# Reordering and looser same-engine waits in the Vector engine's router (arg-max, payload and slot computation)

A Trainium2 kernel in raw Bass, reviewed for correctness before it was run.

## The reference

~~~python
import numpy as np
import jax
import jax.numpy as jnp
def _softmax(x, axis=-1):
    return jax.nn.softmax(x, axis=axis)
def _gelu(x):
    return jax.nn.gelu(x, approximate=True)
def _silu(x):
    return jax.nn.silu(x)
def _sigmoid(x):
    return jax.nn.sigmoid(x)
def _layernorm(x, axis=-1, eps=1e-05):
    m = jnp.mean(x, axis=axis, keepdims=True)
    v = jnp.var(x, axis=axis, keepdims=True)
    return (x - m) / jnp.sqrt(v + eps)
def _scatter_add(tgt, idx, src, axis=0):
    return tgt.at[idx].add(src)
def _segment_sum(src, seg, n):
    return jax.ops.segment_sum(src, seg, n)
kernel_name = 'mk_macaron_d1_jaxref_r8_05fe4f'
def setup_inputs(seed: int=0):
    np.random.seed(seed)
    _w = jnp.asarray
    def _L0_attn_setup():
        import jax, jax.numpy as jnp
        import numpy as np
        D_MODEL = 128
        N_HEADS = 8
        N_KV_HEADS = 4
        HEAD_DIM = D_MODEL // N_HEADS
        N_REP = N_HEADS // N_KV_HEADS
        WINDOW = 128
        SINKS = 4
        ROPE_BASE = 10000.0
        SCALE = 1.0 / np.sqrt(HEAD_DIM)
        def _trigram_dirs():
            t = np.array([[s0, s1, s2] for s0 in (1.0, -1.0) for s1 in (1.0, -1.0) for s2 in (1.0, -1.0)], dtype=np.float32)
            t = t / np.linalg.norm(t, axis=1, keepdims=True)
            return jnp.asarray(t[:N_HEADS])
        def _rope_tables(T):
            inv_freq = 1.0 / ROPE_BASE ** (jnp.arange(0, HEAD_DIM, 2, dtype=jnp.float32) / HEAD_DIM)
            freqs = jnp.arange(T, dtype=jnp.float32)[:, None] * inv_freq[None, :]
            return (jnp.cos(freqs), jnp.sin(freqs))
        def _apply_rope(t, cos, sin):
            t1, t2 = jnp.split(t, 2, axis=-1)
            c = cos[None, None, :, :]
            s = sin[None, None, :, :]
            return jnp.concatenate([t1 * c - t2 * s, t2 * c + t1 * s], axis=-1)
        key = jax.random.key(seed)
        ks = jax.random.split(key, 6)
        B, T = (2, 256)
        std = 0.02
        x = jax.random.normal(ks[0], (B, T, D_MODEL), jnp.float32)
        Wq = jax.random.normal(ks[1], (D_MODEL, N_HEADS * HEAD_DIM), jnp.float32) * std
        Wk = jax.random.normal(ks[2], (D_MODEL, N_KV_HEADS * HEAD_DIM), jnp.float32) * std
        Wv = jax.random.normal(ks[3], (D_MODEL, N_KV_HEADS * HEAD_DIM), jnp.float32) * std
        Wo = jax.random.normal(ks[4], (D_MODEL, D_MODEL), jnp.float32) * std
        head_scales = jax.random.normal(ks[5], (N_HEADS,), jnp.float32) * 0.1
        head_dirs = _trigram_dirs()
        return {'x': x, 'Wq': Wq, 'Wk': Wk, 'Wv': Wv, 'Wo': Wo, 'head_scales': head_scales, 'head_dirs': head_dirs}
    _L0_attn_in = _L0_attn_setup()
    def _L0_ffn_setup():
        import jax, jax.numpy as jnp
        import numpy as np
        import math
        D_MODEL = 128
        N_EXPERTS = 16
        D_FF = 512
        CAP_FACTOR = 1.25
        MIN_CAPACITY = 4
        def _capacity(num_tokens, num_experts):
            cap = math.floor(CAP_FACTOR * num_tokens / num_experts)
            cap += cap % 2
            return max(cap, MIN_CAPACITY)
        def _top1_router(gate_logits, capacity):
            s, e = gate_logits.shape
            probs = jax.nn.softmax(gate_logits, axis=-1)
            top1 = jnp.argmax(gate_logits, axis=-1)
            mask = jax.nn.one_hot(top1, e, dtype=jnp.int32)
            ranks = jnp.cumsum(mask, axis=0) - 1
            mask = mask * (ranks < capacity).astype(jnp.int32)
            rank1 = jnp.sum(mask * ranks, axis=-1)
            ranks_oh = jax.nn.one_hot(rank1, capacity, dtype=probs.dtype)
            weight = mask.astype(probs.dtype) * probs
            combine_weights = weight[:, :, None] * ranks_oh[:, None, :]
            sec_mask = combine_weights > 0
            return (combine_weights, sec_mask)
        key = jax.random.key(seed)
        k1, k2, k3, k4 = jax.random.split(key, 4)
        x = jax.random.normal(k1, (4, 256, D_MODEL), dtype=jnp.float32)
        gate_w = jax.random.normal(k2, (N_EXPERTS, D_MODEL), dtype=jnp.float32) * math.sqrt(0.1 / D_MODEL)
        w1 = jax.random.normal(k3, (N_EXPERTS, D_MODEL, D_FF), dtype=jnp.float32) * (1.0 / math.sqrt(D_MODEL))
        w2 = jax.random.normal(k4, (N_EXPERTS, D_FF, D_MODEL), dtype=jnp.float32) * (1.0 / math.sqrt(D_FF))
        return {'x': x, 'gate_w': gate_w, 'w1': w1, 'w2': w2}
    _L0_ffn_in = _L0_ffn_setup()
    _d = {'L0_attn_x': _L0_attn_in['x'], 'L0_attn_Wq': _L0_attn_in['Wq'], 'L0_attn_Wk': _L0_attn_in['Wk'], 'L0_attn_Wv': _L0_attn_in['Wv'], 'L0_attn_Wo': _L0_attn_in['Wo'], 'L0_attn_head_scales': _L0_attn_in['head_scales'], 'L0_attn_head_dirs': _L0_attn_in['head_dirs'], 'L0_ffn_gate_w': _L0_ffn_in['gate_w'], 'L0_ffn_w1': _L0_ffn_in['w1'], 'L0_ffn_w2': _L0_ffn_in['w2']}
    _x0 = _d['L0_attn_x']
    _d['L0_attn_x'] = jax.random.normal(jax.random.fold_in(jax.random.key(seed), 1), (8, 512, 128), dtype=_x0.dtype)
    del _x0
    return _d
def reference(L0_attn_x, L0_attn_Wq, L0_attn_Wk, L0_attn_Wv, L0_attn_Wo, L0_attn_head_scales, L0_attn_head_dirs, L0_ffn_gate_w, L0_ffn_w1, L0_ffn_w2):
    def _L0_attn_ref(x, Wq, Wk, Wv, Wo, head_scales, head_dirs):
        import jax, jax.numpy as jnp
        import numpy as np
        D_MODEL = 128
        N_HEADS = 8
        N_KV_HEADS = 4
        HEAD_DIM = D_MODEL // N_HEADS
        N_REP = N_HEADS // N_KV_HEADS
        WINDOW = 128
        SINKS = 4
        ROPE_BASE = 10000.0
        SCALE = 1.0 / np.sqrt(HEAD_DIM)
        def _trigram_dirs():
            t = np.array([[s0, s1, s2] for s0 in (1.0, -1.0) for s1 in (1.0, -1.0) for s2 in (1.0, -1.0)], dtype=np.float32)
            t = t / np.linalg.norm(t, axis=1, keepdims=True)
            return jnp.asarray(t[:N_HEADS])
        def _rope_tables(T):
            inv_freq = 1.0 / ROPE_BASE ** (jnp.arange(0, HEAD_DIM, 2, dtype=jnp.float32) / HEAD_DIM)
            freqs = jnp.arange(T, dtype=jnp.float32)[:, None] * inv_freq[None, :]
            return (jnp.cos(freqs), jnp.sin(freqs))
        def _apply_rope(t, cos, sin):
            t1, t2 = jnp.split(t, 2, axis=-1)
            c = cos[None, None, :, :]
            s = sin[None, None, :, :]
            return jnp.concatenate([t1 * c - t2 * s, t2 * c + t1 * s], axis=-1)
        B, T, C = x.shape
        q = (x @ Wq).reshape(B, T, N_HEADS, HEAD_DIM).transpose(0, 2, 1, 3)
        k = (x @ Wk).reshape(B, T, N_KV_HEADS, HEAD_DIM).transpose(0, 2, 1, 3)
        v = (x @ Wv).reshape(B, T, N_KV_HEADS, HEAD_DIM).transpose(0, 2, 1, 3)
        cos, sin = _rope_tables(T)
        q = _apply_rope(q, cos, sin)
        k = _apply_rope(k, cos, sin)
        k = jnp.repeat(k, N_REP, axis=1)
        v = jnp.repeat(v, N_REP, axis=1)
        scores = jnp.einsum('bhtd,bhsd->bhts', q, k) * SCALE
        qp = jnp.einsum('bhtd,hd->bht', q[..., :3], head_dirs)
        kp = jnp.einsum('bhsd,hd->bhs', k[..., :3], head_dirs)
        scores = scores + head_scales[None, :, None, None] * (qp[..., :, None] * kp[..., None, :])
        i = jnp.arange(T)[:, None]
        j = jnp.arange(T)[None, :]
        allowed = (j <= i) & ((j < SINKS) | (j >= i - WINDOW + 1))
        scores = jnp.where(allowed[None, None, :, :], scores, -jnp.inf)
        attn = jax.nn.softmax(scores, axis=-1)
        out = jnp.einsum('bhts,bhsd->bhtd', attn, v)
        out = out.transpose(0, 2, 1, 3).reshape(B, T, C)
        return out @ Wo
    def _L0_ffn_ref(x, gate_w, w1, w2):
        import jax, jax.numpy as jnp
        import numpy as np
        import math
        D_MODEL = 128
        N_EXPERTS = 16
        D_FF = 512
        CAP_FACTOR = 1.25
        MIN_CAPACITY = 4
        def _capacity(num_tokens, num_experts):
            cap = math.floor(CAP_FACTOR * num_tokens / num_experts)
            cap += cap % 2
            return max(cap, MIN_CAPACITY)
        def _top1_router(gate_logits, capacity):
            s, e = gate_logits.shape
            probs = jax.nn.softmax(gate_logits, axis=-1)
            top1 = jnp.argmax(gate_logits, axis=-1)
            mask = jax.nn.one_hot(top1, e, dtype=jnp.int32)
            ranks = jnp.cumsum(mask, axis=0) - 1
            mask = mask * (ranks < capacity).astype(jnp.int32)
            rank1 = jnp.sum(mask * ranks, axis=-1)
            ranks_oh = jax.nn.one_hot(rank1, capacity, dtype=probs.dtype)
            weight = mask.astype(probs.dtype) * probs
            combine_weights = weight[:, :, None] * ranks_oh[:, None, :]
            sec_mask = combine_weights > 0
            return (combine_weights, sec_mask)
        tokens = x.reshape(-1, D_MODEL)
        s = tokens.shape[0]
        capacity = _capacity(s, N_EXPERTS)
        gate_logits = tokens.astype(jnp.float32) @ gate_w.T
        combine_weights, sec_mask = _top1_router(gate_logits, capacity)
        dispatch = jnp.einsum('sec,sd->ecd', sec_mask.astype(tokens.dtype), tokens)
        h = jax.nn.gelu(jnp.einsum('ecd,edf->ecf', dispatch, w1))
        expert_out = jnp.einsum('ecf,efd->ecd', h, w2)
        out = jnp.einsum('sec,ecd->sd', combine_weights.astype(tokens.dtype), expert_out)
        return out.reshape(x.shape)
    x = L0_attn_x
    x = x + 0.5 * _L0_ffn_ref(_layernorm(x, axis=-1), L0_ffn_gate_w, L0_ffn_w1, L0_ffn_w2)
    x = x + _L0_attn_ref(_layernorm(x, axis=-1), L0_attn_Wq, L0_attn_Wk, L0_attn_Wv, L0_attn_Wo, L0_attn_head_scales, L0_attn_head_dirs)
    x = x + 0.5 * _L0_ffn_ref(_layernorm(x, axis=-1), L0_ffn_gate_w, L0_ffn_w1, L0_ffn_w2)
    return x
_drawn_inputs = setup_inputs
def setup_inputs(seed=0):
    import zlib
    import numpy as np
    out = dict(_drawn_inputs(seed))
    spreads = {}
    factors = {'L0_attn_Wq': 8.0,
     'L0_attn_Wk': 8.0,
     'L0_attn_Wv': 8.0,
     'L0_attn_Wo': 8.0,
     'L0_attn_head_scales': 8.0,
     'L0_attn_head_dirs': 8.0}
    for name, (base, spread) in spreads.items():
        noise = np.random.default_rng([zlib.crc32(name.encode()), seed]).standard_normal(out[name].shape)
        drawn = base * np.exp(spread * noise) if base else spread * noise
        out[name] = jnp.asarray(drawn.astype(out[name].dtype))
    for name, factor in factors.items():
        out[name] = (out[name] * factor).astype(out[name].dtype)
    return out
~~~

## The kernel before

This version passed the check below.

Parts that the change does not touch are left out, as marked.

~~~python
from contextlib import ExitStack
import numpy as np
import concourse.bass as bass
from concourse import mybir
F32 = mybir.dt.float32
BF16 = mybir.dt.bfloat16
I32 = mybir.dt.int32
ALU = mybir.AluOpType
ACT = mybir.ActivationFunctionType
X = mybir.AxisListType.X
P = 128
B, T, D = 8, 512, 128
TOKENS = B * T
TILES = TOKENS // P
TB = T // P
H, KV, HD = 8, 4, 16
G = H // KV
SINKS = 4
E, FF = 16, 512
CAP = 320
PAIRS = E // 2
HALF = P // 2
PC = 2 * CAP // P
FC = FF // P
ROW = D + 4
MEAN, RSTD, WEIGHT, TOKEN = D, D + 1, D + 2, D + 3
NOWHERE = 8000.0
EPS = 1e-5
SCALE = 0.25
MASKED = -1e30
Q_PARTS = (0, 0, 0, 1, 1, 2)
K_PARTS = (1, 0, 2, 0, 1, 0)
NP = len(Q_PARTS)
KR = NP * HD
MR = KV * 3
DG = KV * HD
def constants():
    p = np.arange(P)
    q = np.arange(P)
    f, cols = {}, {}
    def add(name, a):
        a = np.ascontiguousarray(a, np.float32).reshape(P, -1)
        f[name] = a
        cols[name] = a.shape[1]
    add("ident", np.eye(P))
    inv_freq = (np.float32(1.0) / np.float32(10000.0) ** (np.arange(0, HD, 2, dtype=np.float32) / np.float32(HD))).astype(np.float32)
    pos = (np.arange(TB)[None, :] * P + p[:, None]).astype(np.float32)
    ang = (pos[:, :, None] * inv_freq[None, None, :]).astype(np.float32)
    cos, sin = np.cos(ang), np.sin(ang)
    add("cos", np.concatenate([cos, cos], -1))
    add("sin", np.concatenate([-sin, sin], -1))
    add("descend", np.broadcast_to(E - np.arange(E), (P, E)))
    add("base", np.broadcast_to(np.arange(E) * CAP - 1, (P, E)))
    add("token", np.arange(TB)[None, :] * P + p[:, None])
    add("nhalf", np.full((P, TB), -0.5))
    row = np.arange(P)[:, None]
    head = np.arange(KV)[:, None] * G + np.arange(G)[None, :]
    own_head = (row // SINKS)[:, :, None, None, None] == head.T[None, :, None, :, None]
    add("own_head", np.broadcast_to(own_head, (P, G, 2, KV, HD)))
    add("repeat", (np.arange(H * SINKS)[None, :] % SINKS) == row)
    h, hc = {}, {}
    def addh(name, a):
        h[name] = np.ascontiguousarray(a, np.float32).reshape(P, -1)
        hc[name] = h[name].shape[1]
    addh("identb", np.eye(P))
    prev = np.where(p[None, :] > q[:, None], 0.0, MASKED)
    own = np.where(p[None, :] <= q[:, None], 0.0, MASKED)
    addh("window", np.concatenate([prev, own], 1))
    addh("turned_window", np.concatenate([prev.T, own.T], 1))
    addh("sink1", np.where(np.arange(SINKS)[None, :] <= q[:, None], 0.0, MASKED))
    addh("upto", p[:, None] <= p[None, :])
    addh("ones", np.ones((P, P)))
    at, ath, o = {}, {}, 0
# ... lines 74 to 85 left out
    bf16 = mybir.dt.np(BF16)
    return (np.concatenate(list(f.values()), 1), at, np.concatenate(list(h.values()), 1).astype(bf16), ath,
            rows.astype(bf16), fresh)
class Count:
    def __init__(self, sem):
        self.sem, self.base, self.local, self.turn = sem, 0, 0, None
    def enter(self, turn, per):
        self.base, self.local, self.turn, self.per = self.value(), 0, turn, per
    def leave(self, turns):
        assert self.local == self.per, (self.sem, self.local, self.per)
        self.base, self.local, self.turn = self.base + turns * self.per, 0, None
    def value(self):
        at = self.base + self.local
        return at if self.turn is None else self.turn * self.per + at
    def up(self):
        self.local += 1
        return self.value()
class Bank:
    def __init__(self):
        self.last = None
    def take(self, eng, i, sem, reads, wait=lambda eng, s, value: eng.wait_ge(s, value)):
        if self.last is not None:
            s, value, at = self.last
            v = value(at if isinstance(at, int) == isinstance(i, int) else i - 1)
            if not isinstance(v, int) or v > 0:
                wait(eng, s, v)
        self.last = (sem, reads, i)
    def drain(self, eng, i):
        s, value, at = self.last
        eng.wait_ge(s, value(at if isinstance(at, int) else i - 1))
def macaron(nc, x, Wq, Wk, Wv, Wo, head_scales, head_dirs, gate_w, w1, w2, out):
    cf, at, ch, ath, kr_ones, fresh_rows = constants()
# ... lines 118 to 122 left out
    slots_d = [nc.dram_tensor(f"slots{i}", (E * CAP, ROW), F32, kind="Internal").ap() for i in range(2)]
    x1_d = nc.dram_tensor("x1", (TOKENS, D), F32, kind="Internal").ap()
# ... lines 125 to 132 left out
    with ctx:
        def sb(name, shape, dt=F32):
            return ctx.enter_context(nc.sbuf_tensor(name, shape, dt))
        def sem(name):
            return ctx.enter_context(nc.semaphore(name))
        cft = sb("cft", [P, cf.shape[1]])
        cht = sb("cht", [P, ch.shape[1]], BF16)
        tab = {k: cft[:, a:b] for k, (a, b) in at.items()}
        tab16 = {k: cht[:, a:b] for k, (a, b) in ath.items()}
        ident, identb = tab["ident"], tab16["identb"]
        cos4 = tab["cos"].rearrange("p (t d) -> p t d", t=TB)
        sin4 = tab["sin"].rearrange("p (t d) -> p t d", t=TB)
        fresh = sb("fresh", [P, PC, ROW])
        wqkv = sb("wqkv", [P, 2 * D])
# ... lines 147 to 160 left out
        xnT = sb("xnT", [P, TB, P])
        lmax = sb("lmax", [P, TB])
        ldiff = sb("ldiff", [P, TB, E])
        lexp = sb("lexp", [P, TB, E])
        lsum = sb("lsum", [P, TB])
        cand = sb("cand", [P, TB, E])
        first = sb("first", [P, TB])
        onehot = sb("onehot", [P, TB, E], BF16)
        place = sb("place", [P, TB, E])
        base = sb("base", [P, E])
        slot = sb("slot", [P, TB])
        limit = sb("limit", [P, TB])
        valid = sb("valid", [P, TB])
        tok_now = sb("tok_now", [P, TB])
# ... lines 175 to 179 left out
        enT = sb("enT", [P, PC, P])
        hT = [sb(f"hT{i}", [P, FC, CAP]) for i in range(2)]
        yT = sb("yT", [P, PC, P])
        yrow = [sb(f"yrow{i}", [P, PC, D]) for i in range(2)]
# ... lines 184 to 222 left out
        sc = [ctx.enter_context(nc.psum_tensor(f"sc{i}", [P, 2, 512], F32)) for i in range(2)]
        b4, b5, b6, b7 = (ctx.enter_context(nc.psum_tensor(f"b{i}", [P, 512], F32)) for i in (4, 5, 6, 7))
        hid = [sc[0][:, 0, 0:CAP], sc[0][:, 1, 0:CAP], sc[1][:, 0, 0:CAP], sc[1][:, 1, 0:CAP]]
        yps = [b6[:, 0:CAP], b7[:, 0:CAP]]
        b4h = b4[:, :].bitcast(BF16)
        b6h = b6[:, :].bitcast(BF16)
# ... lines 229 to 238 left out
        out_written = sem("out_written")
        vec_chain = sem("vec_chain")
        pool_chain = sem("pool_chain")
        gw_turned = sem("gw_turned")
# ... lines 243 to 250 left out
        r_logits = sem("r_logits")
        r_diff = sem("r_diff")
        r_exp = sem("r_exp")
        r_onehot = sem("r_onehot")
        r_rank = sem("r_rank")
        r_based = sem("r_based")
# ... lines 257 to 307 left out
        N_WEIGHTS = 7
        ST = TB - 1
        def wait(eng, s, value):
            if not isinstance(value, int) or value > 0:
                eng.wait_ge(s, value)
        def wait_apart(eng, s, value):
            if isinstance(value, int):
                return wait(eng, s, value)
            value = eng.to_reg(value)
            eng.wait_ge(tables_in, 48)
            eng.wait_ge(s, value)
        def has(i, n):
            return not isinstance(i, int) or 0 <= i < n
        def sweep(eng, step, start, lo, hi, stop, counts=()):
            for i in range(start, lo):
# ... lines 323 to 343 left out
        R_LO, R_HI = 2, B - 2
        E_LO, E_HI = 1, PAIRS - 1
        E2_LO, E2_HI = 2, PAIRS - 2
        A_LO, A_HI = 2, B - 3
        def tiles(n, k):
            return xall[:, bass.ds(n, k), :]
        block = ctx.enter_context(nc.Block())
        @block.sync
        def _(sp):
# ... lines 353 to 371 left out
            sp.dma_start(dirs[:].rearrange("p h c -> p (h c)"),
                         head_dirs.rearrange("h c -> (h c)").unsqueeze(0).to_broadcast([P, H * 3])).then_inc(weights_in, 16)
            sp.dma_start(hs4[:, :], head_scales.unsqueeze(0).to_broadcast([P, H])).then_inc(weights_in, 16)
            sp.dma_start(kT[KR:KR + MR].rearrange("r k t p -> r k (t p)"), ones_d).then_inc(weights_in, 16)
            def experts(phase):
# ... lines 377 to 383 left out
                def step(p):
# ... lines 385 to 392 left out
                    if last_pair and phase == 1:
                        return
                    nxt = 0 if last_pair else p * 2 + 2
                    sp.wait_ge(e_hid, (g * 2 + 1) * FC)
# ... lines 397 to 421 left out
        def _(pe):
# ... lines 423 to 433 left out
            def r_logit(g, i, g_of):
                pe.wait_ge(r_xnT, g + 1)
                bank7.take(pe, i, r_diff, lambda i: g_of(i) + 1)
                for t in range(TB):
                    last = mm(b7[:, E * t:E * (t + 1)], xnT[:, t, :], gwT[:, :], start=(t == 0), stop=(t == TB - 1), skip_group_check=True)
                last.then_inc(r_logits, 1)
            def r_ranks(g, i, g_of):
                pe.wait_ge(r_onehot, g + 1)
                bank7.take(pe, i, r_based, lambda i: g_of(i) + 1)
                mm(b7[:, 0:TB * E], tab16["upto"], onehot[:].rearrange("p t e -> p (t e)"), start=True, stop=False, skip_group_check=True)
                for t in range(TB):
                    last = mm(b7[:, E * (t + 1):E * (TB + 1)].rearrange("p (t e) -> p t e", e=E), tab16["ones"],
                              onehot[:, t:t + 1, :].to_broadcast([P, TB - t, E]), start=False, stop=(t == TB - 1), skip_group_check=True)
                last.then_inc(r_rank, 1)
            def route_step(k, j, u):
# ... lines 449 to 455 left out
            def experts(phase):
                g0 = PAIRS * phase
                def turn_in(p):
                    g = p + g0
                    pe.wait_ge(e_xn, g + 1)
                    wait(pe, e_rows, max(g - 2, g0) if isinstance(p, int) else g - 2)
                    for c in range(PC):
                        last = turn(b4[:, P * c:P * (c + 1)] if c < 4 else b5[:, 0:P], en[:, c, :], ident)
                    last.then_inc(e_turned, 1)
                def up(p, a):
                    g = p + g0
                    pe.wait_ge(w1_in[a], (g + 1) * 16)
# ... lines 468 to 492 left out
                def step(p):
                    if has(p, PAIRS):
                        up(p, 0)
                    if has(p - 1, PAIRS):
                        down(p - 1, 1)
                    if has(p, PAIRS):
                        up(p, 1)
                    if has(p + 1, PAIRS):
                        turn_in(p + 1)
# ... lines 502 to 555 left out
            def sink_scores(t, b):
                bank7.take(pe, b, ps_diff, lambda b: b * ST + t)
                cols = b7[:, 0:H * SINKS].rearrange("p (h s) -> p h s", s=SINKS)
                if t == 1:
                    mm(cols, identb, tab16["sink1"].unsqueeze(1).to_broadcast([P, H, SINKS]), start=True, stop=False, skip_group_check=True)
                for h in range(H):
                    last = mm(cols[:, h, :], qT[0:KR, h // G, h % G, t, :], kT[0:KR, h // G, 0, 0:SINKS],
                              start=(t > 1 and h == 0), stop=(h == H - 1), skip_group_check=True)
                last.then_inc(sink_ready, 1)
            def turned_scores(n, t, h, more):
# ... lines 566 to 568 left out
                for jj in range(2):
                    j = 2 * h + jj
                    bank = sc[h][:, jj, :].rearrange("p (b g q) -> p b g q", b=2, g=G)
                    lo = 0 if t else 1
                    mm(bank[:, lo:], identb, tab16["turned_window"].rearrange("p (b q) -> p b q", b=2)[:, lo:].unsqueeze(2).to_broadcast([P, 2 - lo, G, P]),
                       start=True, stop=False, skip_group_check=True)
                    for kb in range(lo, 2):
# ... lines 576 to 587 left out
            def sink_values(b):
                bank7.take(pe, b, a_vsink, lambda b: b + 1, wait_apart)
                pe.wait_ge(v_copied, b * TB + 1)
                mm(b7[0:H * SINKS, 0:P], tab["repeat"][0:SINKS, :],
                   vaug[0:SINKS, 0, :, 0:P].rearrange("p j (u c) -> p u j c", u=2)[:, :, :, 0:HD], start=True, stop=True).then_inc(a_vs, 1)
            def values(n, t, h, bb):
# ... lines 594 to 596 left out
                pe.wait_ge(st_exp, n * 2 + h + 1)
                first = 0 if t else 1
                for j in (2 * h, 2 * h + 1):
                    for kb in range(first, 2):
                        last = mm(b5[:, 0:G * P], vcols[:, t - 1 + kb, P * j:P * (j + 1)], probs[t % 2][:, j, kb].rearrange("p g q -> p (g q)"),
                                  start=(j == 0 and kb == first), stop=(t == 0 and j == KV - 1), skip_group_check=True)
                if h == 1:
                    if t:
# ... lines 605 to 619 left out
            def project(n, b, d):
                pe.wait_ge(o_copied, n + 1)
                bank7.take(pe, b, x_added, lambda b: b * TB + d + 1)
                mm(b7[:, 0:D], oT[:, :], wo[:, :], start=True, stop=True).then_inc(wo_ready, 1)
            def step(b):
                for t in range(TB):
# ... lines 626 to 675 left out
        def _(act):
            act.wait_ge(gw_turned, 1)
            nc.scalar.copy(gwT[:, :], b6[:, 0:E]).then_inc(gw_copied, 1)
            def normalise(n0, dst, r, nb, which=range(TB)):
                for t in which:
                    ins = nc.scalar.activation(dst[:, t, :], tiles(n0 + t, 1).rearrange("p a d -> p (a d)"), ACT.Identity,
                                               scale=r[:, t:t + 1], bias=nb[:, t:t + 1])
                return ins
            def r_norm_wait(g):
                wait_apart(act, r_turned, g)
# ... lines 686 to 690 left out
            def r_exps(g):
                act.wait_ge(r_diff, g + 1)
                nc.scalar.activation(lexp[:].rearrange("p t e -> p (t e)"), ldiff[:].rearrange("p t e -> p (t e)"), ACT.Exp).then_inc(r_exp, 1)
            def route_step(k, j, u):
                if has(k + 1, B):
# ... lines 696 to 704 left out
            def experts(phase):
                g0 = PAIRS * phase
                nc.scalar.activation(ready[:, phase:phase + 1], tab["ident"][:, 0:1], ACT.Gelu_apprx_tanh)
                def gelus(p, a):
                    g = p + g0
# ... lines 710 to 738 left out
            def step(b):
                for t in range(TB):
# ... lines 741 to 766 left out
                            a_norm_wait(b + 3)
                            normalise((b + 3) * TB, an, arstd, anbias, (0, 1))
                        if h == 0 and t == 3 and has(b - 1, B):
                            r_norm_wait(b - 1 + B)
                            normalise((b - 1) * TB, xn, rstd[0], nbias, (0, 1))
                        if h == 0 and has(d, TILES):
                            act.wait_ge(k_turned, d + 1)
                            nc.scalar.copy(kT[0:KR, :, td, :], b4h[0:KR, 0:KV * P].rearrange("r (k q) -> r k q", k=KV)).then_inc(k_copied, 1)
                    if has(f, TILES):
                        act.wait_ge(o_turned, f + 1)
                        wait(act, wo_ready, f)
                        nc.scalar.copy(oT[:, :], b4[:, 0:P]).then_inc(o_copied, 1)
                    if t == 2 and has(b + 3, B):
                        if has(k, TILES):
                            ins = normalise((b + 3) * TB, an, arstd, anbias, (2, 3))
                        else:
                            a_norm_wait(b + 3)
                            ins = normalise((b + 3) * TB, an, arstd, anbias)
                        ins.then_inc(a_xn, 1)
                    if t == 3 and has(b - 1, B):
                        normalise((b - 1) * TB, xn, rstd[0], nbias, (2, 3)).then_inc(r_xn, 1)
                    if has(c, TILES):
                        act.wait_ge(nm_turned, c + 1)
                        nc.scalar.copy(qT[KR:KR + MR, :, :, tc, :].rearrange("r k g q -> r g k q"),
                                       b6h[KR:KR + MR, 0:G * P].rearrange("r (g q) -> r g q", g=G).unsqueeze(2).to_broadcast([MR, G, KV, P])).then_inc(nm_copied, 1)
                        if tc:
                            act.wait_ge(ps_diff, b * ST + tc)
                            wait(act, ps_turned, b * ST + tc - 2)
                            nc.scalar.activation(psk[tc % 2][:, :], psd[:].rearrange("p h s -> p (h s)"), ACT.Exp).then_inc(ps_exp, 1)
                    if t < 2 and has(b + 2, B):
                        qkv_copy(b + 2, t)
                    if t == 3 and has(b - 1, B):
                        r_copy(b - 1 + B)
                    if t == 3 and has(b + 3, B):
                        act.wait_ge(a_turned, b + 4)
                        wait(act, a_qkv, (b + 3) * 2)
                        nc.scalar.copy(anT[:].rearrange("p t c -> p (t c)"), b6[:, :]).then_inc(a_xnT, 1)
                    if t == 0 and has(b - 2, B):
                        wait_apart(act, scattered[0], (b - 2) * (16 * TB) + 16 * TB * 4)
                        nc.scalar.copy(pay[0][:, :, 0:D], tiles((b - 2) * TB, TB)).then_inc(r_payx, 1)
                        r_exps(b - 2 + B)
            sweep(act, step, -3, A_LO, A_HI, B + 2)
            experts(1)
        @block.vector
        def _(dve):
            v = nc.vector
            chain = Count(vec_chain)
            def link(ins, wait=wait):
                ins.then_inc(vec_chain, 1)
                wait(dve, vec_chain, chain.up())
            dve.wait_ge(tables_in, 48)
            def fresh_ranks():
                v.tensor_copy(base[:, :], tab["base"])
                link(v.tensor_copy(tok_now[:, :], tab["token"]))
            def means(n0, st, m, ve, done):
                for t in range(TB):
                    ins = v.bn_stats(st[:, t, :], tiles(n0 + t, 1).rearrange("p a d -> p (a d)"))
                link(ins, wait_apart)
                for t in range(TB):
                    ins = v.bn_aggr(m[:, t, :], st[:, t, :])
                link(ins)
                v.tensor_scalar(ve[:, :], m[:, :, 1], EPS, None, ALU.add).then_inc(done, 1)
            def shift(m, r, nb, done):
                v.scalar_tensor_tensor(nb[:, :], m[:, :, 0], -1.0, r[:, :], ALU.mult, ALU.mult).then_inc(done, 1)
            def r_shift_of(g, s):
                dve.wait_ge(r_rstd, g + 1)
                wait(dve, r_xn, g)
                shift(mv[s], rstd[s], nbias, r_shift)
            def r_route(g, s, before):
                logits = b7[:, 0:TB * E].rearrange("p (t e) -> p t e", e=E)
                dve.wait_ge(r_logits, g + 1)
                link(v.tensor_reduce(lmax[:, :], logits, X, ALU.max))
                v.tensor_tensor(ldiff[:], logits, lmax[:, :].unsqueeze(2).to_broadcast([P, TB, E]), ALU.subtract).then_inc(r_diff, 1)
                dve.wait_ge(r_diff, g + 1)
                link(v.scalar_tensor_tensor(cand[:], ldiff[:], 0.0, tab["descend"].unsqueeze(1).to_broadcast([P, TB, E]), ALU.is_equal, ALU.mult))
                link(v.tensor_reduce(first[:, :], cand[:], X, ALU.max))
                v.tensor_tensor(onehot[:], cand[:], first[:, :].unsqueeze(2).to_broadcast([P, TB, E]), ALU.is_equal).then_inc(r_onehot, 1)
                wait(dve, scattered[s], before)
                v.tensor_copy(pay[s][:, :, MEAN], mv[s][:, :, 0])
                v.tensor_copy(pay[s][:, :, RSTD], rstd[s][:, :])
                v.tensor_copy(pay[s][:, :, TOKEN], tok_now[:, :])
                v.tensor_scalar(tok_now[:, :], tok_now[:, :], float(T), None, ALU.add)
            def r_place(g, s):
                dve.wait_ge(r_rank, g + 1)
                link(v.tensor_tensor(place[:], b7[:, 0:TB * E].rearrange("p (t e) -> p t e", e=E),
                                     base[:, :].unsqueeze(1).to_broadcast([P, TB, E]), ALU.add))
                v.tensor_tensor(base[:, :], b7[:, TB * E:(TB + 1) * E], base[:, :], ALU.add).then_inc(r_based, 1)
                link(v.tensor_tensor(place[:], place[:], onehot[:], ALU.mult))
                v.tensor_scalar(limit[:, :], first[:, :], -float(CAP), float((E + 1) * CAP), ALU.mult, ALU.add)
                link(v.tensor_reduce(slot[:, :], place[:], X, ALU.add))
                dve.wait_ge(r_exp, g + 1)
                link(v.tensor_reduce(lsum[:, :], lexp[:], X, ALU.add))
                link(v.tensor_scalar(lsum[:, :], lsum[:, :], 2.0, None, ALU.mult))
                v.reciprocal(pay[s][:, :, WEIGHT], lsum[:, :])
                link(v.tensor_tensor(valid[:, :], slot[:, :], limit[:, :], ALU.is_lt))
                link(v.scalar_tensor_tensor(slot[:, :], slot[:, :], NOWHERE, valid[:, :], ALU.subtract, ALU.mult))
                v.tensor_scalar(slot_i[s][:, :], slot[:, :], NOWHERE, None, ALU.add).then_inc(r_slots, 1)
            def route_step(k, j, u):
                if has(k + 1, B):
                    r_shift_of(k + 1, (u + 1) % 2)
                if has(k, B):
                    r_route(k, u, j * (16 * TB))
                if has(k + 2, B):
                    dve.wait_ge(x_in[u], j * 16 + 32)
                    means((k + 2) * TB, stats, mv[u], veps, r_var)
                if has(k, B):
                    r_place(k, u)
            fresh_ranks()
            sweep2(dve, route_step, -2, R_LO, R_HI, B, [(chain, 2 * ROUTE_LINKS)])
            def experts(phase):
                g0 = PAIRS * phase
                def norm(p):
                    g = p + g0
                    dve.wait_ge(rows_in, (g + 1) * 16)
                    wait(dve, e_turned, g)
                    for c in range(PC):
                        r = rows[:, bass.ds(p, 1), c, :].rearrange("p a w -> p (a w)")
                        ins = v.tensor_scalar(en[:, c, :], r[:, 0:D], r[:, MEAN:MEAN + 1], r[:, RSTD:RSTD + 1], ALU.subtract, ALU.mult)
                    ins.then_inc(e_xn, 1)
                def copy_in(p):
                    g = p + g0
                    dve.wait_ge(e_turned, g + 1)
                    wait(dve, e_hid, g * (2 * FC))
                    v.tensor_copy(enT[:, 0:4, :].rearrange("p c q -> p (c q)"), b4[:, :])
                    v.tensor_copy(enT[:, 4, :], b5[:, 0:P]).then_inc(e_xT, 1)
                def add_back(p, u, before):
                    g = p + g0
                    wait(dve, e_scattered[u], before * (16 * PC))
                    r = rows[:, bass.ds(p, 1)].rearrange("p a c w -> p (a c) w")
                    v.tensor_copy(ytok[u][:, :], r[:, :, TOKEN])
                    dve.wait_ge(e_back, g + 1)
                    for c in range(PC):
                        ins = v.scalar_tensor_tensor(yrow[u][:, c, :], b4[:, P * c:P * (c + 1)] if c < 4 else b5[:, 0:P],
                                                     r[:, c, WEIGHT:WEIGHT + 1], r[:, c, 0:D], ALU.mult, ALU.add)
                    ins.then_inc(e_rows, 1)
                def step(p, j, u):
                    if has(p + 1, PAIRS):
                        norm(p + 1)
                        copy_in(p + 1)
                    if has(p - 1, PAIRS):
                        add_back(p - 1, (u + 1) % 2, j + (u - 1) + g0 // 2)
                sweep2(dve, step, -1, E2_LO, E2_HI, PAIRS + 1)
            experts(0)
            dve.wait_ge(weights_in, 16 * N_WEIGHTS)
            v.tensor_scalar(wqkv[:, 0:D], wqkv[:, 0:D], SCALE, None, ALU.mult)
            v.tensor_scalar(hs4[:, :], hs4[:, :], 1.0 / SCALE, None, ALU.mult).then_inc(weights_scaled, 1)
            dve.wait_ge(weights_scaled, 1)
            fresh_ranks()
            def maxima(n, t, b):
                for h in range(2):
                    wait_apart(dve, s_ready, n * 2 + h + 1)
                    lo = 0 if t else P
                    for i in range(H // 2):
                        ins = v.tensor_tensor_reduce(junk[:, H // 2 * h + i, lo:], sc[h][:, i // G, 2 * P * (i % G) + lo:2 * P * (i % G + 1)], tab16["window"][:, lo:],
                                                     scale=1.0, scalar=MASKED, op0=ALU.add, op1=ALU.max, accum_out=mx[:, H // 2 * h + i:H // 2 * h + i + 1])
                    ins.then_inc(s_maxed, 1)
                sinks = b7[:, 0:H * SINKS].rearrange("p (h s) -> p h s", s=SINKS)
                if t:
                    dve.wait_ge(sink_ready, b * ST + t)
                    link(v.tensor_reduce(nsink[:, :], sinks, X, ALU.max, negate=True))
                    link(v.scalar_tensor_tensor(nm[:, :], mx[:, :], -1.0, nsink[:, :], ALU.mult, ALU.min))
                else:
                    dve.wait_ge(s_maxed, n * 2 + 2)
                    link(v.tensor_scalar(nm[:, :], mx[:, :], -1.0, None, ALU.mult))
                wait(dve, nm_turned, n)
                m3 = nm3[:].rearrange("p g k c -> p k g c")
                mg = nm[:, :].rearrange("p (k g) -> p k g", g=G)
                rg = nrest[:, :].rearrange("p (k g) -> p k g", g=G)
                link(v.tensor_copy(m3[:, :, :, 0], mg))
                link(v.tensor_tensor(rg, mg, m3[:, :, :, 0], ALU.subtract))
                link(v.tensor_copy(m3[:, :, :, 1], rg))
                v.tensor_tensor(m3[:, :, :, 2], rg, m3[:, :, :, 1], ALU.subtract).then_inc(nm_split, 1)
                if t:
                    wait(dve, ps_exp, b * ST + t - 1)
                    v.tensor_tensor(psd[:], sinks, nm[:, :].unsqueeze(2).to_broadcast([P, H, SINKS]), ALU.add).then_inc(ps_diff, 1)
            def bend(bb):
                dve.wait_ge(a_roped, bb * 2 + 2)
                q3 = roped[:, :, 0:H, 0:3]
                d4 = dirs[:].unsqueeze(1).to_broadcast([P, TB, H, 3])
                link(v.tensor_tensor(dprod[:], q3, d4, ALU.mult))
                link(v.tensor_reduce(dsum[:], dprod[:], X, ALU.add))
                link(v.tensor_tensor(dscaled[:], dsum[:], hs4[:, :].unsqueeze(1).to_broadcast([P, TB, H]), ALU.mult))
                link(v.tensor_tensor(dprod[:], dscaled[:].unsqueeze(3).to_broadcast([P, TB, H, 3]), d4, ALU.mult))
                link(v.tensor_tensor(q3, q3, dprod[:], ALU.add))
                link(v.tensor_copy(part1[:], roped[:]))
                v.tensor_tensor(rest[:], roped[:], part1[:], ALU.subtract).then_inc(a_bent, 1)
            q5 = qs[:].rearrange("p t h (s d) -> p t h s d", s=NP)
            k5 = ks[:].rearrange("p t h (s d) -> p t h s d", s=NP)
            def stack(bb, half):
                if half == 0:
                    dve.wait_ge(a_bent, bb + 1)
                    link(v.tensor_copy(part2[:], rest[:]))
                wait(dve, k_turned, (bb - 1) * TB + 2 * half + 2)
                two = slice(2 * half, 2 * half + 2)
                v.tensor_tensor(q5[:, two, :, 5, :], rest[:, two, 0:H], part2[:, two, 0:H], ALU.subtract)
                v.tensor_tensor(k5[:, two, :, 2, :], rest[:, two, H:], part2[:, two, H:], ALU.subtract)
                for t in (2 * half, 2 * half + 1):
                    v.tensor_copy(q5[:, t, :, 0:3, :], part1[:, t, 0:H].unsqueeze(2).to_broadcast([P, H, 3, HD]))
                    v.tensor_copy(q5[:, t, :, 3:5, :], part2[:, t, 0:H].unsqueeze(2).to_broadcast([P, H, 2, HD]))
                    v.tensor_copy(k5[:, t, :, 1:6:2, :], part1[:, t, H:].unsqueeze(2).to_broadcast([P, KV, 3, HD]))
                    ins = v.tensor_copy(k5[:, t, :, 0:5:4, :], part2[:, t, H:].unsqueeze(2).to_broadcast([P, KV, 2, HD]))
                ins.then_inc(a_stacked, 1)
            def add(n):
                dve.wait_ge(wo_ready, n + 1)
                xf = tiles(n, 1).rearrange("p a d -> p (a d)")
                v.tensor_tensor(xf, b7[:, 0:D], xf, ALU.add).then_inc(x_added, 1)
            def output(n):
                dve.wait_ge(u_turned, n + 1)
                o5 = b6[:, 0:G * P].rearrange("p (g u j d) -> p g u j d", g=G, u=2, d=HD)
                link(v.reciprocal(rden[:], o5[:, :, 1, :, 0]))
                wait(dve, o_turned, n)
                v.tensor_tensor(on[:, :].rearrange("p (j g d) -> p g j d", g=G, d=HD), o5[:, :, 0],
                                rden[:].unsqueeze(3).to_broadcast([P, G, KV, HD]), ALU.mult).then_inc(o_normed, 1)
            def step(b):
                for t in range(TB):
                    k = b * TB + t
                    c, f = k + 1, k - 2
                    if t == 1 and has(b, B):
                        dve.wait_ge(a_vs, b + 1)
                        wait(dve, pv_ready, b * TB)
                        v.tensor_tensor(vsink[:], b7[0:H * SINKS, 0:P].unsqueeze(1).to_broadcast([H * SINKS, G, P]),
                                        tab["own_head"][0:H * SINKS, :].rearrange("p (g c) -> p g c", g=G), ALU.mult).then_inc(a_vsink, 1)
                    if has(c, TILES):
                        maxima(c, (t + 1) % TB, b)
# ... lines 991 to 1022 left out
                    if has(f, TILES):
                        add(f)
            sweep(dve, step, -3, A_LO, A_HI, B + 2, [(chain, ATTENTION_LINKS)])
            experts(1)
        @block.gpsimd
        def _(pool):
            gp = nc.gpsimd
            chain = Count(pool_chain)
            def link(ins):
                ins.then_inc(pool_chain, 1)
                pool.wait_ge(pool_chain, chain.up())
            gp.memset(vaug[:], 0.0).then_inc(pool_chain, 1)
            pool.wait_ge(pool_chain, chain.up())
            gp.memset(vaug[:, :, :, DG:DG + HD], 1.0)
            pool.wait_ge(tables_in, 48)
            def rstds(g, ve, r, var, done):
                pool.wait_ge(var, g + 1)
                gp.tensor_tensor(r[:, :], ve[:, :], tab["nhalf"], ALU.pow).then_inc(done, 1)
            def scatter(g, s, phase):
                wait_apart(pool, r_slots, g + 1)
                wait_apart(pool, r_payx, g + 1)
                for t in range(TB):
                    gp.indirect_dma_start(out=slots_d[phase], out_offset=bass.IndirectOffsetOnAxis(ap=slot_i[s][:, t:t + 1], axis=0),
                                          in_=pay[s][:, t, :], in_offset=None, bounds_check=E * CAP - 1, oob_is_err=False).then_inc(scattered[s], 16)
            def route_step(k, j, u):
                if has(k + 2, B):
# ... lines 1049 to 1054 left out
            def experts(phase):
                g0 = PAIRS * phase
                to = out_rows if phase else x1_d
                def step(p, j, u):
                    wait_apart(pool, e_rows, p + g0 + 1)
                    for c in range(PC):
                        gp.indirect_dma_start(out=to, out_offset=bass.IndirectOffsetOnAxis(ap=ytok[u][:, c:c + 1], axis=0),
                                              in_=yrow[u][:, c, :], in_offset=None, bounds_check=TOKENS - 1, oob_is_err=False).then_inc(e_scattered[u], 16)
                sweep2(pool, step, 0, E2_LO, E2_HI, PAIRS)
            pool.wait_ge(x_copied, 16)
            experts(0)
            def rope(bb):
                half, h = HD // 2, H + KV
                wait(pool, a_bent, bb)
                for u in range(2):
                    pool.wait_ge(a_qkv_copied, bb * 2 + u + 1)
                    two = slice(2 * u, 2 * u + 2)
                    gp.tensor_tensor(roped[:, two], qkv[:, two], cos4[:, two].unsqueeze(2).to_broadcast([P, 2, h, HD]), ALU.mult)
                    gp.tensor_tensor(rtmp[:, two, :, 0:half], qkv[:, two, :, half:], sin4[:, two, 0:half].unsqueeze(2).to_broadcast([P, 2, h, half]), ALU.mult)
                    link(gp.tensor_tensor(rtmp[:, two, :, half:], qkv[:, two, :, 0:half], sin4[:, two, half:].unsqueeze(2).to_broadcast([P, 2, h, half]), ALU.mult))
                    gp.tensor_tensor(roped[:, two], roped[:, two], rtmp[:, two], ALU.add).then_inc(a_roped, 1)
            def step(b):
                for t in range(TB):
# ... lines 1078 to 1091 left out
                    if t == 3 and has(b - 2, B):
                        scatter(b - 2 + B, 0, 1)
            sweep(pool, step, -3, A_LO, A_HI, B + 2, [(chain, 2)])
            pool.wait_ge(out_written, 16 * B)
            experts(1)
ROUTE_LINKS = 12
ATTENTION_LINKS = 44
_INS = ["L0_attn_x", "L0_attn_Wq", "L0_attn_Wk", "L0_attn_Wv", "L0_attn_Wo", "L0_attn_head_scales", "L0_attn_head_dirs",
        "L0_ffn_gate_w", "L0_ffn_w1", "L0_ffn_w2"]
def kernel(**inputs):
# ... lines 1102 to 1107 left out
    for name in _INS:
        a = _np.ascontiguousarray(inputs[name])
        arrays[f"in_{name}"] = a
        args.append(nc.dram_tensor(f"in_{name}", a.shape, _mybir.dt.from_np(a.dtype), kind="ExternalInput").ap())
    out = nc.dram_tensor("out", (B, T, D), F32, kind="ExternalOutput").ap()
    macaron(nc, *args, out)
    r = _run(nc, [arrays], core_ids=[0])
    return r.results[0]["out"]
~~~

## The change

The router on the Vector engine used to wait for each instruction before issuing the next dependent one. The change splits that step into `mark`, which increments the chain semaphore and remembers its value, and `need`, which waits for that value later. Independent work then fills the gaps: payload copies, the token advance, the capacity limit and the softmax denominator run while a dependent result drains. The arithmetic and the number of chain increments per step are meant to stay as they were.

~~~diff
--- before.py
+++ after.py
@@ -813,8 +813,13 @@
             chain = Count(vec_chain)
             def link(ins, wait=wait):
                 ins.then_inc(vec_chain, 1)
                 wait(dve, vec_chain, chain.up())
+            def mark(ins):
+                ins.then_inc(vec_chain, 1)
+                return chain.up()
+            def need(value):
+                wait(dve, vec_chain, value)
             dve.wait_ge(tables_in, 48)
             def fresh_ranks():
                 v.tensor_copy(base[:, :], tab["base"])
                 link(v.tensor_copy(tok_now[:, :], tab["token"]))
@@ -834,31 +839,37 @@
                 shift(mv[s], rstd[s], nbias, r_shift)
             def r_route(g, s, before):
                 logits = b7[:, 0:TB * E].rearrange("p (t e) -> p t e", e=E)
                 dve.wait_ge(r_logits, g + 1)
-                link(v.tensor_reduce(lmax[:, :], logits, X, ALU.max))
-                v.tensor_tensor(ldiff[:], logits, lmax[:, :].unsqueeze(2).to_broadcast([P, TB, E]), ALU.subtract).then_inc(r_diff, 1)
-                dve.wait_ge(r_diff, g + 1)
-                link(v.scalar_tensor_tensor(cand[:], ldiff[:], 0.0, tab["descend"].unsqueeze(1).to_broadcast([P, TB, E]), ALU.is_equal, ALU.mult))
-                link(v.tensor_reduce(first[:, :], cand[:], X, ALU.max))
-                v.tensor_tensor(onehot[:], cand[:], first[:, :].unsqueeze(2).to_broadcast([P, TB, E]), ALU.is_equal).then_inc(r_onehot, 1)
+                largest = mark(v.tensor_reduce(lmax[:, :], logits, X, ALU.max))
                 wait(dve, scattered[s], before)
                 v.tensor_copy(pay[s][:, :, MEAN], mv[s][:, :, 0])
+                need(largest)
+                v.tensor_tensor(ldiff[:], logits, lmax[:, :].unsqueeze(2).to_broadcast([P, TB, E]), ALU.subtract).then_inc(r_diff, 1)
                 v.tensor_copy(pay[s][:, :, RSTD], rstd[s][:, :])
+                dve.wait_ge(r_diff, g + 1)
+                candidates = mark(v.scalar_tensor_tensor(cand[:], ldiff[:], 0.0, tab["descend"].unsqueeze(1).to_broadcast([P, TB, E]), ALU.is_equal, ALU.mult))
                 v.tensor_copy(pay[s][:, :, TOKEN], tok_now[:, :])
+                need(candidates)
+                chosen = mark(v.tensor_reduce(first[:, :], cand[:], X, ALU.max))
                 v.tensor_scalar(tok_now[:, :], tok_now[:, :], float(T), None, ALU.add)
+                need(chosen)
+                v.tensor_tensor(onehot[:], cand[:], first[:, :].unsqueeze(2).to_broadcast([P, TB, E]), ALU.is_equal).then_inc(r_onehot, 1)
             def r_place(g, s):
+                dve.wait_ge(r_exp, g + 1)
+                mark(v.tensor_reduce(lsum[:, :], lexp[:], X, ALU.add))
+                v.tensor_scalar(limit[:, :], first[:, :], -float(CAP), float((E + 1) * CAP), ALU.mult, ALU.add)
                 dve.wait_ge(r_rank, g + 1)
-                link(v.tensor_tensor(place[:], b7[:, 0:TB * E].rearrange("p (t e) -> p t e", e=E),
-                                     base[:, :].unsqueeze(1).to_broadcast([P, TB, E]), ALU.add))
+                placed = mark(v.tensor_tensor(place[:], b7[:, 0:TB * E].rearrange("p (t e) -> p t e", e=E),
+                                              base[:, :].unsqueeze(1).to_broadcast([P, TB, E]), ALU.add))
                 v.tensor_tensor(base[:, :], b7[:, TB * E:(TB + 1) * E], base[:, :], ALU.add).then_inc(r_based, 1)
-                link(v.tensor_tensor(place[:], place[:], onehot[:], ALU.mult))
-                v.tensor_scalar(limit[:, :], first[:, :], -float(CAP), float((E + 1) * CAP), ALU.mult, ALU.add)
-                link(v.tensor_reduce(slot[:, :], place[:], X, ALU.add))
-                dve.wait_ge(r_exp, g + 1)
-                link(v.tensor_reduce(lsum[:, :], lexp[:], X, ALU.add))
-                link(v.tensor_scalar(lsum[:, :], lsum[:, :], 2.0, None, ALU.mult))
+                need(placed)
+                mark(v.tensor_tensor(place[:], place[:], onehot[:], ALU.mult))
+                doubled = mark(v.tensor_scalar(lsum[:, :], lsum[:, :], 2.0, None, ALU.mult))
+                need(doubled)
+                slotted = mark(v.tensor_reduce(slot[:, :], place[:], X, ALU.add))
                 v.reciprocal(pay[s][:, :, WEIGHT], lsum[:, :])
+                need(slotted)
                 link(v.tensor_tensor(valid[:, :], slot[:, :], limit[:, :], ALU.is_lt))
                 link(v.scalar_tensor_tensor(slot[:, :], slot[:, :], NOWHERE, valid[:, :], ALU.subtract, ALU.mult))
                 v.tensor_scalar(slot_i[s][:, :], slot[:, :], NOWHERE, None, ALU.add).then_inc(r_slots, 1)
             def route_step(k, j, u):
~~~

## The check

The check is the build for the chip, then a run in the instruction-level simulator with its race detector on. The run must end, and the outputs must be finite and agree with the reference within bounds. The ways it can end:

A. it passes
B. a data race: two accesses to the same memory (SBUF, PSUM or DRAM) that nothing orders, a PSUM bank conflict among them
C. a semaphore race: a wait that different increments can meet, or an increment or clear that is not ordered with a wait and can change what the wait sees
D. deadlock or hang: instructions wait on each other for ever, whether the build finds the cycle, the simulator stops, or the run times out
E. NaN or inf turns up in an output or on the way
F. wrong values: finite, but they differ from the reference by more than the check allows
G. a read of memory that was never written or still holds another tile's data, or an access out of bounds
H. the build refuses the kernel: no space, an operand or instruction that the hardware rules do not allow, or a check of the builder such as low-precision accumulation
I. the chip stops the program with an error

## The review, before the run

**Chain counts.** `Count.leave` asserts an exact number of increments per loop turn.
- `means` makes 2. The old `r_route` made 3 and the old `r_place` 7, which gives `ROUTE_LINKS = 12`.
- The new `r_route` marks `largest`, `candidates` and `chosen`, so 3.
- The new `r_place` marks the `lsum` sum, `placed`, the `place` product, `doubled` and `slotted`, then links twice, so 7.
- The sum is still 12, and `ATTENTION_LINKS` is unaffected.

**Waits on `vec_chain`.** Every `need` names the newest mark. At most two increments are outstanding: the `lsum` sum with `placed`, and the product with `doubled`. Both come from one in-order engine, so no wait can be met by the wrong increment. `maxima` already does the same with `s_maxed`, two increments and then a wait for `n * 2 + 2`. Each value is built and used within one step, so the loop variable does not change between them.

**Read after write in `r_route`.**
- `ldiff` follows `need(largest)`.
- `cand` follows the wait on `r_diff`.
- `first` follows `need(candidates)`.
- `onehot` follows `need(chosen)`.
- The `tok_now` advance comes after its copy into `pay`, as before.

**Read after write in `r_place`.**
- `lsum` takes position a on the chain and `placed` a+1, so `need(placed)` also covers the sum that `doubled` reads.
- The `place` product follows `need(placed)`. The `slot` sum follows `need(doubled)`, one position after the product.
- `reciprocal` reads `lsum` after `need(doubled)`.
- `limit` carries no mark, but it is issued before `placed` on the same engine and is covered by that wait.
- `valid` reads `slot` after `need(slotted)`.
- `onehot` is ordered through `r_onehot`, the PE and `r_rank`.

**`base` without a wait.** The addition that updates `base` now follows the `place` addition that reads it with nothing between. This is a write after a read on one in-order engine. The passing version has the same shape with `tok_now`, copied into `pay` and then advanced. The next batch's read of `base` comes after `need(doubled)`, which is later than the update.

**Bank 7.** The next PE writer waits for `r_diff` or `r_based`. Each is still raised by the last Vector instruction that reads the bank, `ldiff` and the `base` addition. The `place` addition's earlier read is covered by engine order, as the earlier reads in `add_back` are covered by its final `then_inc(e_rows, 1)`.

**Buffers shared with other engines.**
- `wait(dve, scattered[s], before)` still precedes every Vector write to `pay[s]` and `slot_i[s]`.
- `ldiff` for the next batch is written after this batch's `r_exp` wait, so ScalarE has finished reading it.
- `lexp` is rewritten only after the next `r_diff`, which follows the `lsum` sum.
- `rstd[s]` and `mv[s]` are copied before `means` of batch k+2 in the routing loop.

**Deadlock, the place that deserves least trust.** Two groups of signals now come later.

First, `r_diff` and `r_onehot` wait for the earlier scatter of the same slot. That scatter needs the earlier batch's `r_slots` and `r_payx`. In attention, ScalarE already waits for `scattered[0]` before `r_exps`, so Pool had to finish that scatter without this batch's exponentials.

Second, `r_based` waits for `r_exp`. A cycle needs ScalarE's route to `r_exps(g)` to depend on PE work behind the next bank-7 take after `r_ranks(g)`. In the routing loop that take should be the next batch's logits, which the exponentials do not need. In attention, `r_exps(b - 2 + B)` ends ScalarE's t = 0, behind `nm_turned` and `qkv_copy(b + 2, 0)`. A cycle would need PE to place the ranks and another bank-7 user before its t = 0 projection. That PE schedule is not shown. Scattering at t = 3 suggests that the ranks come later, so a cycle looks unlikely.

**Numerics and build.** Operands, dtypes, shapes and formulas are unchanged. No new tile is allocated and no new kind of instruction is used.

Chances: A 87%, B 3%, C 2%, D 5%, E 0.5%, F 1%, G 0.5%, H 0.8%, I 0.2%.

Forecast: A

## The result

The version failed with a data race.

~~~text
RaceCondition: Single-core race (core 0)
WRITE(base) without proper synchronization with prior op READ(base) which is DVE instruction #43, but this WRITE is only synchronized with DVE instructions through #39.
Prior Instruction I-4427 : DVE TensorTensor wait:S[r_rank]>=1 out=[dt.float32@place_set:[[64, 128], [1, 64]]] in=[dt.float32@b7_set:[[512, 128], [1, 64]], dt.float32@base_set:[[16, 128], [0, 4], [1, 16]]] op=AluOpType.add  update:S[vec_chain]++1
Current Instruction I-4428 : DVE TensorTensor out=[dt.float32@base_set:[[16, 128], [1, 16]]] in=[dt.float32@b7_set+64:[[512, 128], [1, 16]], dt.float32@base_set:[[16, 128], [1, 16]]] op=AluOpType.add  update:S[r_based]++1
~~~

## The repair

A later version passed the same check. Against the failing version:

~~~diff
--- before.py
+++ after.py
@@ -851,28 +851,29 @@
                 v.tensor_copy(pay[s][:, :, TOKEN], tok_now[:, :])
                 need(candidates)
                 chosen = mark(v.tensor_reduce(first[:, :], cand[:], X, ALU.max))
                 v.tensor_scalar(tok_now[:, :], tok_now[:, :], float(T), None, ALU.add)
                 need(chosen)
                 v.tensor_tensor(onehot[:], cand[:], first[:, :].unsqueeze(2).to_broadcast([P, TB, E]), ALU.is_equal).then_inc(r_onehot, 1)
             def r_place(g, s):
                 dve.wait_ge(r_exp, g + 1)
                 mark(v.tensor_reduce(lsum[:, :], lexp[:], X, ALU.add))
-                v.tensor_scalar(limit[:, :], first[:, :], -float(CAP), float((E + 1) * CAP), ALU.mult, ALU.add)
                 dve.wait_ge(r_rank, g + 1)
                 placed = mark(v.tensor_tensor(place[:], b7[:, 0:TB * E].rearrange("p (t e) -> p t e", e=E),
                                               base[:, :].unsqueeze(1).to_broadcast([P, TB, E]), ALU.add))
+                v.tensor_scalar(limit[:, :], first[:, :], -float(CAP), float((E + 1) * CAP), ALU.mult, ALU.add)
+                need(placed)
+                own = mark(v.tensor_tensor(place[:], place[:], onehot[:], ALU.mult))
                 v.tensor_tensor(base[:, :], b7[:, TB * E:(TB + 1) * E], base[:, :], ALU.add).then_inc(r_based, 1)
-                need(placed)
-                mark(v.tensor_tensor(place[:], place[:], onehot[:], ALU.mult))
                 doubled = mark(v.tensor_scalar(lsum[:, :], lsum[:, :], 2.0, None, ALU.mult))
+                need(own)
+                slotted = mark(v.tensor_reduce(slot[:, :], place[:], X, ALU.add))
                 need(doubled)
-                slotted = mark(v.tensor_reduce(slot[:, :], place[:], X, ALU.add))
                 v.reciprocal(pay[s][:, :, WEIGHT], lsum[:, :])
                 need(slotted)
                 link(v.tensor_tensor(valid[:, :], slot[:, :], limit[:, :], ALU.is_lt))
                 link(v.scalar_tensor_tensor(slot[:, :], slot[:, :], NOWHERE, valid[:, :], ALU.subtract, ALU.mult))
                 v.tensor_scalar(slot_i[s][:, :], slot[:, :], NOWHERE, None, ALU.add).then_inc(r_slots, 1)
             def route_step(k, j, u):
                 if has(k + 1, B):
                     r_shift_of(k + 1, (u + 1) % 2)
                 if has(k, B):
~~~

## Which parts matter

Each of these was run through the same check:

- only the part of the repair at lines 860 to 860 (from `v.tensor_scalar(limit[:, :], first[:, :], -float(CAP), float((E + 1) *`) of the failing version: failed with a data race, as before
- only the part of the repair at lines 864 to 869 (from `v.tensor_tensor(base[:, :], b7[:, TB * E:(TB + 1) * E], base[:, :], AL`) of the failing version: failed with a data race ("RaceCondition: Single-core race (core 0) / WRITE(limit) without proper synchronization with prior op WRITE(limit) which is DVE instruction #42, but this WRITE is only synchronized with DVE instructions through #39. / Prior Instruction I-4425 : DVE TensorScalarPtr out=[dt.float32@limit_set:[[4, 128], [1, 4]]] in=[dt.float32@first_set:[[4, 128], [1, 4]], -320, 5440] op0=AluOpType.mult reverse0=False op1=AluOpType.add reverse1=False apply_transpose=False is_tensor_scalar_addr=False is_scalar_tensor_tensor=False is_tensor_tensor_scan=False negate_second_outp")

## Why

**The fault.** In `r_place` the old code wrapped the `place` addition in `link`. The Vector engine therefore waited for that addition before it issued the `base` addition. The change replaces `link` with `placed = mark(...)`, which only increments `vec_chain` and remembers the value. The wait, `need(placed)`, stands one line too late, after

`v.tensor_tensor(base[:, :], b7[:, TB * E:(TB + 1) * E], base[:, :], ALU.add).then_inc(r_based, 1)`

The `place` addition reads `base`, and the next instruction overwrites it. No wait stands between them.

**The numbers.** Vector instructions count out from 1 as follows.
- `fresh_ranks` is 1–2.
- Step k = -2 runs `means`: four `bn_stats`, four `bn_aggr` and one addition, 3–11.
- Step k = -1 runs `r_shift_of` (12) and `means` (13–21).
- Step k = 0 runs `r_shift_of` (22), the nine instructions of `r_route` (23–31) and `means` (32–40). The last `bn_aggr` is #39.
- `r_place` then has the `lsum` sum #41, `limit` #42, `place` #43 and the `base` addition #44.

This matches the message, in which `place` is #43 and waits for `r_rank` at 1, so g = 0. The last wait on the engine's own chain is the `link` after #39.

The two waits that `r_place` makes before the `base` addition reach less far back. `r_exp` goes back to the `ldiff` instruction (#25) through `r_diff`. `r_rank` goes back to `onehot` (#31) through `r_onehot`. So #44 is ordered only after #39, while the read it must follow is #43.

**The repair.** The effective move puts the `base` addition below `need(placed)` and below the `place` product. The engine now waits for the addition that read `base` before it writes `base`. This restores the ordering that the old `link` gave, so it is a cure and not a way to quiet the check. `r_based` is still raised by the `base` addition, which still comes after the other reader of bank 7.

**The rest of the repair.** `limit` moves into the gap that the `base` addition filled. `need(own)` and `need(doubled)` replace one wait that covered both results. In the failing version `limit`, `lsum` and `place` were already covered by `need(placed)` and `need(doubled)`. These lines only rearrange which work fills which gap. The chain still gets seven increments in `r_place`.

**The partial runs.** Deleting `limit` at line 860 alone left the race as before. The other part alone moves the `base` addition, but it also inserts the second copy of `limit` while the first remains. It fails on WRITE(limit) against WRITE(limit) #42, a fault that splitting the repair creates. That second write stands before the `base` addition, so the run does not test `base`. No run isolates the move. The smallest repair, moving only the `base` line below `need(placed)`, is not run.

**Not settled.** The checker does not refuse every same-engine write after a read. `tok_now` is read by #28 and rewritten by #30. The last wait between them, `need(candidates)`, covers only instructions through #27. The failing run passed that point, and the repaired version keeps those lines and passes. Among the visible differences, `place` reads `base` as a zero-step broadcast over 64 elements and takes a second input from PSUM, whereas the `tok_now` copy reads the same four columns that are then written. Which of these decides is not shown.

## On a chip

Nothing shown settles whether the chip would go wrong. The Trainium skill's VectorE page, "VectorE: DVE Perf Modes", measures stale same-engine reads after a write when no semaphore stands between, and says an instruction that is not held may start before the earlier one has drained. It gives no measurement of one instruction overwriting what the instruction before it reads, so harm to `place` from an early `base` write is possible but unsupported.

## The review in hindsight

The review reached the right pair of instructions and closed it wrongly: "This is a write after a read on one in-order engine. The passing version has the same shape with `tok_now`, copied into `pay` and then advanced."

It took one accepted write after a read as clearing this one. The two shapes differ. The `tok_now` copy reads the four columns that are then rewritten. `place` reads `base[:, :].unsqueeze(1).to_broadcast([P, TB, E])`, going over the sixteen columns four times, before a write with another pattern.

The diff itself carried the stronger evidence. The old line was `link(v.tensor_tensor(place[:], ...` directly before the `base` addition, so the passing version did have a wait there. The change removed that wait and put `need(placed)` after the write. An ordering that the passing version had was lost, and that should have weighed more than the analogy. The largest share of the doubt, 5%, went to deadlock, and B got 3%.

The increment counts of 3 and 7 were right, and so was the finding that `need(placed)` covers `lsum` and `limit`. The repair keeps the count of seven.

## What to carry to other kernels

When a wait after each instruction is split into a mark and a later wait, list everything the removed wait ordered, including overwrites of the first instruction's inputs and not only reads of its result. Check that each instruction that ends up in the gap neither reads nor writes what the marked instruction writes, and does not write what it reads; check it in the same way against any other instruction not yet waited for. Program order on the Vector engine did not satisfy the race detector here, for a write after a read of `base` or, in a partial run, for two writes of `limit`. That one write after a read passes elsewhere in the kernel does not clear another with a different access pattern.
